# A change to a kernel

A Trainium2 kernel in raw Bass. Each change is traced through the code before it is run; then its result is given, and at the end why.

## The inputs

The reference program's inputs, by name, type and shape:

~~~text
x: float32 [4, 512, 256]
ctx_2048: float32 [4, 1024, 512]
mask_S_fk1: float32 [512]
mask_S_fk0: float32 [512]
L0_xattn_Wq: float32 [256, 1024]
L0_xattn_Wk: float32 [512, 1024]
L0_xattn_Wv: float32 [512, 1024]
L0_xattn_Wo: float32 [1024, 256]
L0_xattn_bo: float32 [256]
L0_xattn_token_indices_A: int32 [2]
L0_xattn_token_indices_B: int32 [2]
L1_xattn_wq: float32 [256, 256]
L1_xattn_wk: float32 [512, 64]
L1_xattn_wv: float32 [512, 64]
L1_xattn_wo: float32 [256, 256]
L1_xattn_norm_w: float32 [256]
L2_xattn_Wq: float32 [256, 1024]
L2_xattn_Wk: float32 [512, 1024]
L2_xattn_Wv: float32 [512, 1024]
L2_xattn_Wo: float32 [1024, 256]
L2_xattn_bo: float32 [256]
L2_xattn_token_indices_A: int32 [2]
L2_xattn_token_indices_B: int32 [2]
L3_xattn_Wq: float32 [256, 1024]
L3_xattn_Wk: float32 [512, 1024]
L3_xattn_Wv: float32 [512, 1024]
L3_xattn_Wo: float32 [1024, 256]
L3_xattn_bo: float32 [256]
L3_xattn_token_indices_A: int32 [2]
L3_xattn_token_indices_B: int32 [2]
~~~

## The kernel

This version passes the check below. Parts that the changes do not touch are left out, as marked.

~~~python
from contextlib import ExitStack
import concourse.bass as bass
from concourse import mybir
ALU = mybir.AluOpType
ACT = mybir.ActivationFunctionType
F32 = mybir.dt.float32
F16 = mybir.dt.float16
I32 = mybir.dt.int32
AX_X = mybir.AxisListType.X
P = 128
B, TQ, C = 4, 512, 256
TK, CT = 1024, 512
CQ, CK, KT, QT = C // P, CT // P, TK // P, TQ // P
LAYERS, PAIRS, HD, GD = 4, 8, 64, 16
STARTS = (0, PAIRS * B, (PAIRS + 4) * B, (2 * PAIRS + 4) * B)
N = (3 * PAIRS + 4) * B
GROUPED = 1
G0, G1 = STARTS[1], STARTS[2]
GH = 4
GV = 32
WIDE = (0, 2, 3)
HALF = 512
RING = 6
SUPPRESS = 20.0
EPS = 1e-5
# ... lines 26 to 29 left out
WQ0, WK0, WV0 = 0, CQ * P, (CQ + CK) * P
GK0 = 2 * CQ * P
WCOLS = WV0 + CK * P
BIG = 3.0e38
NONE = 4096
N_CONST = 9
FLAG_LO, FLAG_M, FLAG_GQ, FLAG_GK, FLAG_EPS, FLAG_GM, FLAG_G1 = range(7)
ADDS = KT - 1
def layer_of(p):
    return max(n for n in range(LAYERS) if p >= STARTS[n])
def grouped(p):
    return G0 <= p < G1
# ... lines 42 to 51 left out
def units(p):
    return KT * wides(p) + 2 * KT * groups(p)
def queries(p):
    return wides(p) + 2 * groups(p)
def values_before(p):
    return 2 * wides(p) + 2 * min(groups(p), B)
def has_values(p):
    return not G0 + B <= p < G1
def loads_before(w):
    return 3 * w - min(max(w - G0 // B, 0), (G1 - G0) // B)
# ... lines 62 to 69 stand in the diff
def late_queries(s):
    return s in (G0 - 2, G0 - 1)
# ... lines 72 to 77 stand in the diff
    users = []
    def then(kind, p, bank=None):
        users.append((kind, p, (1 - users[-1][2] if users else 0) if bank is None else bank))
# ... lines 81 to 126 stand in the diff
            then("out0", s - 1, 1)
            then("out1", s - 1, 1)
        else:
            then("k0", s + 2, 1)
            then("sum", s - 1, 0)
        then("k1", s + 2, 1)
        then("pv", s, 0)
# ... lines 134 to 137 left out
        then("q0", s + 2, 1)
        if has_values(s + 1) and grouped(s + 1):
            then("v1", s + 1, 1)
        if grouped(s + 2):
# ... lines 142 to 147 stand in the diff
            then("v1", s + 1, 1)
            then("nm0", s + 1, 1)
    return users
def reaches(eng, sem, value):
    if value > 0:
        eng.wait_ge(sem, value)
def build(nc, a, out):
    with ExitStack() as ctx:
        def sb(name, shape, dt):
            return ctx.enter_context(nc.sbuf_tensor(name, shape, dt))
        def sem(name):
            return ctx.enter_context(nc.semaphore(name))
        x32 = sb("x32", [P, CQ, B * TQ], F32)
        xh = sb("xh", [P, CQ, B * TQ], F16)
        xl = sb("xl", [P, CQ, B * TQ], F16)
# ... lines 163 to 181 left out
        rinv = sb("rinv", [P, TQ], F32)
        o_h = sb("o_h", [P, TQ], F16)
        o_l = sb("o_l", [P, TQ], F16)
        nmx = sb("nmx", [P, 2, QT, 2], F32)
        nm_w = sb("nm_w", [P, QT, 2, HD], F16)
        nmg = sb("nmg", [P, 2, QT, GH], F32)
        q_part = sb("q_part", [P, TQ], F16)
        sel = sb("sel_sb", [P, P], F32)
        sq = sb("sq", [P, CQ, TQ], F32)
        v_rms = sb("v_rms", [P, TQ], F32)
        y_rms = sb("y_rms", [P, TQ], F32)
        iota = sb("iota_sb", [P, TK], F16)
        ident = sb("ident_sb", [P, P], F16)
        ones = sb("ones_sb", [P, HD], F32)
        mean = sb("mean_sb", [P, P], F32)
        bias_q = sb("bias_q", [P, TQ], F16)
        flags = sb("flags_sb", [P, 7], F32)
        tok_f = sb("tok_f", [P, 3, 4], F32)
        bo = sb("bo_sb", [P, 3 * CQ], F32)
        norm_w = sb("norm_w_sb", [P, CQ], F32)
        stage = [pt[:, 2 * i:2 * i + 2, :].rearrange("p a n -> p (a n)").rearrange("p (c k) -> p c k", c=CK)
                 for i in range(3)]
        STAGE_OF = (0, 1, 2, 0, 1, 2, 1, 2)
        LAST_IN_STAGE = (3, 6, 7)
        tok_i = y_rms[:, 0:12].bitcast(I32).rearrange("p (w t) -> p w t", w=3)
        tok_w = v_rms[:, 0:12].rearrange("p (w t) -> p w t", w=3)
        nmg_w = ext_q[:].rearrange("p a n -> p (a n)").rearrange("p (t h n) -> p t h n", t=QT, h=GH)
        nmg_min = nmx[:].rearrange("p a t h -> p (a t h)")
        spare = bias_m[:].rearrange("p t k -> p (t k)")
        wv_raw = spare[:, 0:1024].bitcast(F32)
# ... lines 212 to 218 stand in the diff
        ps_sm = ctx.enter_context(nc.psum_tensor("ps_sm", [P, 2, HALF], F32))
        ps_j = ctx.enter_context(nc.psum_tensor("ps_j", [P, 2, HALF], F32))
# ... lines 221 to 229 left out
        s_wo_h = sem("s_wo_h")
        s_wo_l = sem("s_wo_l")
        s_init = sem("s_init")
        s_ext_k = sem("s_ext_k")
        s_dve = sem("s_dve")
        s_act = sem("s_act")
        s_pool = sem("s_pool")
        s_xs = sem("s_xs")
        s_k = sem("s_k")
        s_k_h = sem("s_k_h")
        s_k_l = sem("s_k_l")
        s_q = sem("s_q")
# ... lines 242 to 246 left out
        s_max = sem("s_max")
# ... lines 248 to 264 left out
        s_x = sem("s_x")
        s_bias = sem("s_bias")
        s_bias_sb = sem("s_bias_sb")
        s_sq = sem("s_sq")
# ... lines 269 to 274 stand in the diff
        s_pv = sem("s_pv")
        s_g_o = sem("s_g_o")
# ... lines 277 to 284 left out
        def bank(kind, p):
            return ps_j[:, place[kind, p], :]
# ... lines 287 to 291 left out
        def maxima_in(p, u):
            late = G0 < p <= G1 or p == G0 and u >= KT
# ... lines 294 to 299 stand in the diff
        @block.sync
        def _(sp):
# ... lines 302 to 308 left out
            def load_w(w):
                layer, q = layer_of_set(w), w - STARTS[layer_of_set(w)] // B
# ... lines 311 to 320 left out
            def load_wo(w):
                layer, q = layer_of_set(w), w - STARTS[layer_of_set(w)] // B
                reaches(sp, s_wo_l, w)
                sp.dma_start(wo_raw[:], a[f"wo{layer}"][q * P:(q + 1) * P, :]).then_inc(s_wo_in, 16)
            def load_group_values():
                sp.wait_ge(s_max, units(G0))
# ... lines 327 to 357 left out
        def _(pool):
            G = nc.gpsimd
            chain = [0]
            def link(ins):
                chain[0] += 1
                ins.then_inc(s_pool, 1)
                pool.wait_ge(s_pool, chain[0])
            def split_x(layer, b):
                if layer == 0:
                    pool.wait_ge(s_x_in[b], 16)
                    pool.wait_ge(s_const, 16 * (N_CONST - 1))
                else:
# ... lines 370 to 389 stand in the diff
                pool.wait_ge(s_exp, n + 1)
                if kt == 1:
                    reaches(pool, s_sum, p - 1)
                    if G1 <= p < G1 + 2:
                        pool.wait_ge(s_pv, KT * (groups(p) + p - G1 - 1))
                    first = pt[:, (n - 1) % RING, :]
                else:
                    pool.wait_ge(s_acc, ADDS * wides(p) + kt - 1)
                    first = total
                G.tensor_tensor(total, first, pt[:, n % RING, :], ALU.add).then_inc(s_acc, 1)
            def column_of_ones(p, half):
                pool.wait_ge(s_v_sb, values_before(p) + 1 + half)
                v = values_of(p)[:, half * 4:half * 4 + 4, :].rearrange("p k (g c) -> p k g c", c=GV)
                G.memset(v[:, :, :, GD:GD + 1], 1.0).then_inc(s_ones, 1)
            def normalize(p):
# ... lines 405 to 410 left out
                G.tensor_tensor(o, o, rinv[:], ALU.mult).then_inc(s_o, 1)
            def output_lo(p):
                pool.wait_ge(s_o_h, p + 1)
                reaches(pool, s_out, 2 * p)
                G.tensor_tensor(o_l[:], o_un[:, p % 2, :], o_h[:], ALU.subtract).then_inc(s_o_l, 1)
            for s in range(-2, N + 1):
                now, far, past = 0 <= s < N, 0 <= s + 2 < N, 0 <= s - 1
                summing = now and not grouped(s)
                if far and layer_of(s + 2) != GROUPED and s + 2 - STARTS[layer_of(s + 2)] < B:
# ... lines 420 to 427 stand in the diff
                    add(s, 2)
                if past:
# ... lines 430 to 439 stand in the diff
                    column_of_ones(s + 1, 1)
        @block.tensor
        def _(pe):
            MM = nc.tensor.matmul
            filled = [0]
            def take(kind, p):
# ... lines 446 to 449 left out
                if earlier:
                    before, m, _ = earlier[-1]
                    if before == "pvb":
                        pe.wait_ge(s_o_un, wides(m) + 1)
                    elif before == "pv":
# ... lines 455 to 462 stand in the diff
                        pe.wait_ge(s_k_l, 2 * m + 1 + int(before[1]))
                    elif before == "pva":
                        pe.wait_ge(s_pva_sb, wides(m) + 1)
                    elif before in ("out0", "out1"):
                        pe.wait_ge(s_x, 2 * m + 1 + int(before[3]))
                    elif before in ("nm0", "nm1"):
                        if grouped(m):
                            pe.wait_ge(s_tile, 2 * groups(m) + 1 + int(before[2]))
# ... lines 471 to 474 left out
                    else:
                        pe.wait_ge(s_q_l, queries(m) + 1 + int(before[1]))
# ... lines 477 to 483 left out
            def project_k(p, half, part=None):
                b, r, w = batch_of(p), set_of(p) % 2, GK0 if grouped(p) else WK0
                keys = slice(half * HALF, (half + 1) * HALF)
                if part != 1:
                    pe.wait_ge(s_w_l, set_of(p) + 1)
                    pe.wait_ge(s_ctx_l, 2 * b + half + 1)
                    take(f"k{half}", p)
                chunks = range(CK) if part is None else range(2 * part, 2 * part + 2)
                done = products(
                    bank(f"k{half}", p),
                    [(w_h[:, r, w + c * P:w + (c + 1) * P], w_l[:, r, w + c * P:w + (c + 1) * P],
                      ctx_h[:, b, c, keys], ctx_l[:, b, c, keys]) for c in chunks], part != 1, part != 0)
                if part != 0:
                    done.then_inc(s_k, 1)
            def project_q(p, tile):
                b, r, n = batch_of(p), set_of(p) % 2, 2 * P if grouped(p) else P
                pe.wait_ge(s_xs, B * layer_of(p) + b + 1)
                dst = take(f"q{tile}", p)
                cols = [slice(WQ0 + c * n + tile * P, WQ0 + c * n + (tile + 1) * P) for c in range(CQ)]
                products(dst, [(w_h[:, r, cols[c]], w_l[:, r, cols[c]], of_batch(xh, b)[:, c], of_batch(xl, b)[:, c])
                               for c in range(CQ)]).then_inc(s_q, 1)
            def project_v(p, half):
# ... lines 506 to 512 left out
                for k in range(4):
                    kt = slice((half * 4 + k) * P, (half * 4 + k + 1) * P)
# ... lines 515 to 518 left out
            def project_out(p, c):
                pe.wait_ge(s_o_l, p + 1)
                pe.wait_ge(s_wo_l, set_of(p) + 1)
                dst = take(f"out{c}", p)
                cc = slice(c * P, (c + 1) * P)
                products(dst, [(wo_h[:, cc], wo_l[:, cc], o_h[:], o_l[:])]).then_inc(s_out, 1)
            def maxima(p, u):
                r = p % 3
                if grouped(p):
                    t, half, tile = u // 4, u // 2 % 2, u % 2
                    pe.wait_ge(s_k_l, 2 * p + 1 + half)
                    pe.wait_ge(s_q_l, queries(p) + 1 + tile)
                else:
                    t, half, tile = u // 2, u % 2, 0
                    pe.wait_ge(s_k_h, 2 * p + 1 + half)
                    pe.wait_ge(s_q_h, queries(p) + 1)
                if p == G0 and KT <= u < KT + 2:
                    pe.wait_ge(s_exp, units(G0))
                elif p == G1 + 1 and u == 0:
                    pe.wait_ge(s_exp, units(G1))
                elif G0 < p <= G1 or p == G0 and u >= KT:
                    pe.wait_ge(s_max, units(p) + u - 1)
                else:
                    reaches(pe, s_max, units(p) + u)
                dst = maxima_in(p, u)
                for h in range(2):
                    d = slice(h * HD, (h + 1) * HD)
                    last = MM(dst[:, h, :], queries_in(p, tile)[d, t * P:(t + 1) * P],
                              k_h[d, r, half * HALF:(half + 1) * HALF], start=True, stop=True)
                last.then_inc(s_max_mm, 1)
# ... lines 549 to 556 left out
            def scores(p, i):
                r, layer = p % 3, layer_of(p)
# ... lines 559 to 564 left out
                for side in range(2):
                    kt = 2 * i + side
# ... lines 567 to 574 left out
                for j in range(4):
                    kt, rows = 2 * i + j % 2, slice(32 * j, 32 * j + 32)
# ... lines 577 to 580 left out
            def group_scores(p, j):
                kt, tile, r = j // 2, j % 2, p % 3
# ... lines 583 to 605 left out
            def attend(p, part):
                pe.wait_ge(s_exp, units(p) + 4 * part + 4)
                pe.wait_ge(s_v_sb, values_before(p) + 1 + part)
                dst = take("pvb" if part else "pva", p)
                for k in range(4):
                    kt = part * 4 + k
                    for h in range(2):
                        last = MM(dst[h * HD:(h + 1) * HD, :], values_of(p)[:, kt, h * HD:(h + 1) * HD],
                                  pt[:, (units(p) + kt) % RING, h * TQ:(h + 1) * TQ], start=k == 0, stop=k == 3)
                last.then_inc(s_pvb if part else s_pva, 1)
            def sums(p):
                if grouped(p):
                    pe.wait_ge(s_g_o, groups(p) + 1)
                    MM(take("sum", p), sel[:], o_un[:, p % 2, :], start=True, stop=True).then_inc(s_sum, 1)
# ... lines 620 to 626 left out
            def mean_squares(b):
                pe.wait_ge(s_sq, b + 1)
                dst = take("ms", b)
                for c in range(CQ):
                    last = MM(dst, mean[:], sq[:, c, :], start=c == 0, stop=c == CQ - 1)
                last.then_inc(s_ms, 1)
            def bias_matrix(n):
                w, t, half = n // 8, n % 8 // 2, n % 2
                pe.wait_ge(s_ext_k, w + 1)
                buf = 1 if WIDE[w] == 2 else 0
                MM(take("bias", n), bias_q[0:32, t * P:(t + 1) * P], ext_k[0:32, buf, half * HALF:(half + 1) * HALF],
                   start=True, stop=True).then_inc(s_bias, 1)
            pe.wait_ge(s_const, 16 * (N_CONST - 1))
            pe.wait_ge(s_init, 1)
            def wide_slot(s):
                now, nxt, far, past = 0 <= s < N, 0 <= s + 1 < N, 0 <= s + 2 < N, 0 <= s - 1 < N
                unit = [0]
                def peak():
                    if nxt:
# ... lines 646 to 655 stand in the diff
                if past and not grouped(s - 1):
                    attend(s - 1, 1)
                if past:
# ... lines 659 to 673 left out
                if past:
                    project_out(s - 1, 1)
                score_block(3)
                if nxt and has_values(s + 1):
                    project_v(s + 1, 1)
# ... lines 679 to 696 stand in the diff
                sums(s - 1)
                maxima(s, 13)
                project_k(s + 2, 0, 1)
                maxima(s, 14)
                maxima(s, 15)
            def group_slot(s):
                first, last = s == G0, s == G1 - 1
                if first:
                    first_group_slot()
                for i in range(20 if last else 16):
                    if not last:
                        maxima(s + 1, i)
                    elif i < 16 and i % 2 == 0:
                        maxima(s + 1, i // 2)
                    if i >= 4:
# ... lines 712 to 718 stand in the diff
                    if i == 0 and s > G0 + 1:
# ... lines 720 to 730 stand in the diff
                        project_k(s + 2, 1, i - 8)
                    if i >= 8 and i % 2 == 0:
                        group_attend(s, i // 2 - 4)
                    if i == 10:
                        if has_values(s + 1) and not last:
                            project_v(s + 1, 0)
                        if early_bias(s) is not None:
                            bias_matrix(early_bias(s))
                    if i == 11:
                        project_q(s + 2, 0)
                    if i == 12 and has_values(s + 1) and not last:
# ... lines 742 to 747 stand in the diff
                        project_out(s - 1, 1)
                    if last and i == 17:
# ... lines 750 to 758 left out
                else:
                    wide_slot(s)
        @block.scalar
        def _(act):
            A = nc.scalar.activation
            chain = [0]
            def link(ins):
                chain[0] += 1
                ins.then_inc(s_act, 1)
                act.wait_ge(s_act, chain[0])
            def context_hi(n):
                act.wait_ge(s_ctx_in[STAGE_OF[n]], 16 * (1 + STAGE_OF[:n].count(STAGE_OF[n])))
                keys = slice(n % 2 * HALF, (n % 2 + 1) * HALF)
                A(ctx_h[:, n // 2, :, keys], stage[STAGE_OF[n]], ACT.Copy).then_inc(s_ctx_h, 1)
            def weights_hi(w):
                r = w % 2
                act.wait_ge(s_w_in, 16 * loads_before(w + 1))
                if w >= 2:
                    act.wait_ge(s_v, values_before(B * (w - 1)))
                    act.wait_ge(s_k, 2 * B * (w - 1))
                    act.wait_ge(s_q, queries(B * (w - 1)))
                if layer_of_set(w) == GROUPED:
# ... lines 781 to 784 left out
                    A(w_h[:, r, cc], w_raw[:, cc], ACT.Copy, scale=WS).then_inc(s_w_h, 1)
                else:
                    A(w_h[:, r], w_raw[:], ACT.Copy, scale=WS).then_inc(s_w_h, 1)
            def group_values_hi():
                act.wait_ge(s_wv_in, 16)
                A(wv_h, wv_raw, ACT.Copy, scale=WS).then_inc(s_wv_h, 1)
            def wo_hi(w):
                act.wait_ge(s_wo_in, 16 * (w + 1))
                reaches(act, s_out, 2 * B * w)
                A(wo_h[:], wo_raw[:], ACT.Copy, scale=WS).then_inc(s_wo_h, 1)
            def keys_hi(p, half):
# ... lines 796 to 798 left out
                if grouped(p):
                    A(k_l[:, r, keys], bank(f"k{half}", p), ACT.Identity, bias=flags[:, FLAG_G1:FLAG_G1 + 1],
                      scale=flags[:, FLAG_GK:FLAG_GK + 1]).then_inc(s_k_h, 1)
                else:
                    A(k_h[:, r, keys], bank(f"k{half}", p), ACT.Copy, scale=1 / WS).then_inc(s_k_h, 1)
            def queries_hi(p, tile=0):
                act.wait_ge(s_q, queries(p) + 1 + tile)
                if grouped(p):
                    act.wait_ge(s_q_l, queries(p) + tile)
                    A(q_part[:], bank(f"q{tile}", p), ACT.Copy, scale=flags[:, FLAG_GQ:FLAG_GQ + 1]).then_inc(s_q_h, 1)
                else:
                    reaches(act, s_st, units(p - 2))
                    A(q_h[:, p % 3, :], bank("q0", p), ACT.Copy, scale=QS).then_inc(s_q_h, 1)
            def values(p, half):
# ... lines 813 to 821 left out
                A(values_of(p)[:, half * 4:half * 4 + 4, :], bank(f"v{half}", p).rearrange("p (k d) -> p k d", k=4),
                  ACT.Copy, scale=VS / WS).then_inc(s_v_sb, 1)
            def exponentials(p, j):
                n = units(p) + j
                act.wait_ge(s_st, n + 1)
                if n >= RING:
                    q, k = owner(n - RING)
                    if grouped(q):
                        act.wait_ge(s_pv, KT * groups(q) + k // 2 + 1)
# ... lines 831 to 835 left out
                src = ps_sm[:] if grouped(p) else ps_st[:, j % 2]
                A(pt[:, n % RING, :], src.rearrange("p h q -> p (h q)"), ACT.Exp).then_inc(s_exp, 1)
            def sums_out(p):
                act.wait_ge(s_sum, p + 1)
                reaches(act, s_o, p)
                A(rinv[:], bank("sum", p), ACT.Copy).then_inc(s_sum_sb, 1)
            def first_half_out(p):
                act.wait_ge(s_pva, wides(p) + 1)
                reaches(act, s_o_l, p - 1)
                A(o_un[:, p % 2, :], bank("pva", p), ACT.Copy).then_inc(s_pva_sb, 1)
            def group_out(p):
                act.wait_ge(s_pv, KT * (groups(p) + 1))
                reaches(act, s_o_l, p - 1)
                A(o_un[:, p % 2, :], bank("pv", p), ACT.Copy).then_inc(s_g_o, 1)
            def columns_of_maxima(p):
                reaches(act, s_nm, queries(p))
                if grouped(p):
                    act.wait_ge(s_comb, groups(p) + 1)
                    act.wait_ge(s_st, units(G0))
                    A(nmg_w.rearrange("p t h n -> p (t h) n"),
                      nmg_min.unsqueeze(2).broadcast_to([P, QT * GH, HD]), ACT.Copy).then_inc(s_nm16, 1)
                else:
                    act.wait_ge(s_max, units(p) + KT)
# ... lines 859 to 861 left out
            def output_hi(p):
                act.wait_ge(s_o, p + 1)
                reaches(act, s_out, 2 * p)
                A(o_h[:], o_un[:, p % 2, :], ACT.Copy).then_inc(s_o_h, 1)
            def squares(b):
                act.wait_ge(s_x, 2 * (G0 - B + b) + 2)
                reaches(act, s_xs, B * GROUPED + b)
                A(sq[:], of_batch(x32, b), ACT.Square).then_inc(s_sq, 1)
# ... lines 870 to 885 stand in the diff
            context_hi(0)
            weights_hi(0)
            for n in range(1, 4):
# ... lines 889 to 894 stand in the diff
                if grouped(s - 1):
                    group_out(s - 1)
# ... lines 897 to 902 stand in the diff
                    group_values_hi()
                if past:
# ... lines 905 to 913 stand in the diff
                    output_hi(s - 1)
                if far:
# ... lines 916 to 929 stand in the diff
                    values(s + 1, 1)
                if late_queries(s):
                    queries_hi(s + 2)
# ... lines 933 to 947 stand in the diff
                    if i == 7 and not first:
                        group_out(s - 1)
                    if i == 8 and not first:
# ... lines 951 to 958 left out
                        exponentials(s, i - 4)
                    elif not first:
# ... lines 961 to 973 stand in the diff
                            values(s + 1, 0)
                        if early_bias(s) is not None:
                            bias_out(early_bias(s))
# ... lines 977 to 992 left out
        def _(dve):
            V = nc.vector
            chain = [0]
            def link(ins):
                chain[0] += 1
                ins.then_inc(s_dve, 1)
                dve.wait_ge(s_dve, chain[0])
# ... lines 1000 to 1003 left out
            def context_lo(n):
                dve.wait_ge(s_ctx_h, n + 1)
                keys = slice(n % 2 * HALF, (n % 2 + 1) * HALF)
                V.tensor_tensor(ctx_l[:, n // 2, :, keys], stage[STAGE_OF[n]], ctx_h[:, n // 2, :, keys],
                                ALU.subtract).then_inc(s_ctx_l, 1)
# ... lines 1009 to 1025 left out
            def token_rows(w, step):
# ... lines 1027 to 1041 left out
                elif step == 2:
                    last = V.scalar_tensor_tensor(own_t, iota[:], equal(1), own_t, ALU.is_equal, ALU.max)
                elif step == 3:
                    last = V.scalar_tensor_tensor(other_t, iota[:], equal(3), other_t, ALU.is_equal, ALU.max)
# ... lines 1046 to 1063 left out
            def maxima(p, u):
                dve.wait_ge(s_max_mm, units(p) + u + 1)
                src = maxima_in(p, u)
                if grouped(p):
                    t, half, tile = u // 4, u // 2 % 2, u % 2
                    if u == 0:
                        reaches(dve, s_comb, groups(p))
                    V.tensor_reduce(nmg[:, half, t, 2 * tile:2 * tile + 2], src, AX_X, ALU.max, negate=True
                                    ).then_inc(s_max, 1)
                    return
                t, half = u // 2, u % 2
                if u == 0:
                    reaches(dve, s_nm16, p)
                if half:
                    dve.wait_ge(s_max, units(p) + u)
                dve.wait_ge(s_bias_sb, 8 * WIDE.index(layer_of(p)) + u + 1)
                for h in range(2):
                    last = V.tensor_tensor_reduce(
                        out=src[:, h, :], in0=src[:, h, :], in1=bias_m[:, t, half * HALF:(half + 1) * HALF], scale=-1.0,
                        scalar=nmx[:, 0, t, h:h + 1] if half else BIG, op0=ALU.add, op1=ALU.min,
                        accum_out=nmx[:, half, t, h:h + 1])
                last.then_inc(s_max, 1)
            def both_halves(p):
                dve.wait_ge(s_max, units(p + 1))
# ... lines 1088 to 1090 left out
            def group_rows(p, tile):
                dve.wait_ge(s_nm, queries(p) + 1 + tile)
                q = queries_in(p, tile)
                V.scalar_tensor_tensor(q, bank(f"nm{tile}", p), flag(FLAG_GM), q, ALU.mult, ALU.add).then_inc(s_tile, 1)
            def extra_rows(p):
                dve.wait_ge(s_nm, queries(p) + 1)
# ... lines 1097 to 1099 left out
            def second_half(p):
# ... lines 1101 to 1103 left out
                V.tensor_tensor(o, bank("pvb", p), o, ALU.add).then_inc(s_o_un, 1)
            def reciprocal(p, part):
                dve.wait_ge(s_sum_sb, p + 1)
                r = rinv[:, part * 256:(part + 1) * 256]
                V.reciprocal(r, r).then_inc(s_rinv, 1)
            def add_out(p, c):
                dve.wait_ge(s_out, 2 * p + c + 1)
                reaches(dve, s_x, 2 * (p - B) + c + 1)
                xs = x32[:, c, batch_of(p) * TQ:(batch_of(p) + 1) * TQ]
                V.scalar_tensor_tensor(xs, bank(f"out{c}", p), 1 / (WS * VS), xs, ALU.mult, ALU.add).then_inc(s_x, 1)
# ... lines 1114 to 1125 stand in the diff
            dve.wait_ge(s_const, 16 * (N_CONST - 1))
            link(V.tensor_scalar(norm_w[:], norm_w[:], WS, None, ALU.mult))
            link(V.tensor_copy(tok_f[:], tok_i))
            link(V.tensor_scalar(tok_w, tok_f[:], 0.0, float(TK), ALU.is_lt, ALU.mult))
# ... lines 1130 to 1134 left out
            V.tensor_tensor(bias_q[:], mask_t, sq[:, 1, :], ALU.subtract).then_inc(s_init, 1)
# ... lines 1136 to 1143 left out
            def wide_slot(s):
                now, nxt, far, past = 0 <= s < N, 0 <= s + 1 < N, 0 <= s + 2 < N, 0 <= s - 1 < N
# ... lines 1146 to 1159 left out
                        token_rows(w, s - start)
                if past and not grouped(s - 1):
# ... lines 1162 to 1177 stand in the diff
                if far and not late_queries(s):
                    queries_lo(s + 2)
# ... lines 1180 to 1193 left out
            def group_slot(s):
                first, last = s == G0, s == G1 - 1
# ... lines 1196 to 1210 stand in the diff
                for i in range(16):
                    if i in (3, 4):
# ... lines 1213 to 1219 left out
                    if not last:
                        maxima(s + 1, i)
                    elif i % 2 == 0:
# ... lines 1223 to 1234 stand in the diff
                        reciprocal(s - 1, i // 2 - 4)
                if not last:
                    both_halves(s + 1)
                if not first:
                    add_out(s - 1, 0)
                if s % B == 0:
                    weights_lo(set_of(s) + 1)
                if last:
                    add_out(s - 1, 1)
                    extra_rows(s + 1)
            for s in range(-2, N + 1):
                if grouped(s):
                    group_slot(s)
                else:
                    wide_slot(s)
def constants(np):
    rows = np.arange(P)
    flags = np.zeros((P, 7), np.float32)
    flags[:, FLAG_LO] = np.isin(rows % 32, (1, 3))
    flags[:, FLAG_M] = rows % 32 == 4
    flags[:, FLAG_GQ] = GQS * (rows % HD // GD == 2)
    flags[:, FLAG_GK] = (rows % HD // GD == 1) / WS
    flags[:, FLAG_EPS] = EPS
    flags[:, FLAG_GM] = rows % HD == 3 * GD
    flags[:, FLAG_G1] = -1.0 * (rows % HD == 3 * GD)
    sel = (rows[:, None] == rows[None, :] // GV * GV + GD).astype(np.float32)
    iota = np.tile(np.arange(TK, dtype=np.float16), (P, 1))
    return {"ident": np.eye(P, dtype=np.float16), "flags": flags, "iota": iota, "sel": sel}
# ... lines 1263 to 1281 left out
    for i, layer in enumerate(WIDE):
# ... lines 1283 to 1302 left out
~~~

## The check

Each version is built for the chip and then run in the instruction-level simulator with its race detector on. The run must end, and the outputs must be finite and agree with the reference within bounds. A version can fail by a data race, a semaphore race, a deadlock, NaN or inf, wrong values, a read of memory that it has not written, or a refusal by the build. The simulator fills memory that was never written with NaN and refuses most reads of bytes that still belong to an earlier tile.

## Change 1, to the kernel above

~~~diff
--- before.py
+++ after.py
@@ -62,8 +62,6 @@
 def owner(n):
     p = max(q for q in range(n // KT + 1) if units(q) <= n)
     return p, n - units(p)
-def first_of_wide(p):
-    return p in (STARTS[i] for i in WIDE)
 def rms_batch(s):
     b = s - (G0 - 2)
     return b if 0 <= b < B else None
@@ -72,6 +70,10 @@
 def early_bias(s):
     i = s - (G1 - 2 - 7)
     return 8 + i if 0 <= i < 8 else None
+def last_bias(s, gap, after):
+    if after and gap < 0:
+        s, gap = s - 1, 3
+    return 16 + 2 * gap + after if s == STARTS[3] - 2 else None
 def added(kt):
     return max(kt, 1)
 def bank_users():
@@ -81,46 +83,59 @@
     for s in range(-2, N + 1):
         now, nxt, far, past = 0 <= s < N, 0 <= s + 1 < N, 0 <= s + 2 < N, 0 <= s - 1 < N
         if not grouped(s):
+            def bias(gap, after):
+                if last_bias(s, gap, after) is not None:
+                    then("bias", last_bias(s, gap, after))
+            bias(-1, 1)
             if rms_batch(s) is not None:
-                then("ms", rms_batch(s))
-            if past:
-                if not grouped(s - 1):
-                    then("pvb", s - 1)
-                then("sum", s - 1)
-            if far:
-                then("k0", s + 2)
+                then("ms", rms_batch(s), 0)
+                then("pvb", s - 1, 1)
+                then("sum", s - 1, 1)
+                then("k0", s + 2, 1)
+            else:
+                if past:
+                    if not grouped(s - 1):
+                        then("pvb", s - 1)
+                    then("sum", s - 1)
+                if far:
+                    then("k0", s + 2)
+            bias(0, 0)
+            bias(0, 1)
             if nxt and has_values(s + 1):
                 then("v0", s + 1)
             if far:
                 then("k1", s + 2)
                 if not late_queries(s):
                     then("q0", s + 2)
+            bias(1, 0)
+            bias(1, 1)
             if past:
                 then("out0", s - 1)
             if now:
                 then("pva", s)
             if past:
                 then("out1", s - 1)
+            bias(2, 0)
+            bias(2, 1)
             if nxt and has_values(s + 1):
                 then("v1", s + 1)
             if late_queries(s):
                 then("q0", s + 2)
                 then("q1", s + 2)
-            if far and first_of_wide(s + 2):
+            if s == -2:
                 for i in range(8):
-                    then("bias", 8 * WIDE.index(layer_of(s + 2)) + i)
+                    then("bias", i)
             if nxt and not grouped(s + 1):
                 then("nm0", s + 1)
+            bias(3, 0)
             continue
         if s == G0:
-            then("ms", rms_batch(s), 1)
             then("pvb", s - 1, 0)
             then("k0", s + 2, 1)
             then("sum", s - 1, 0)
+            then("ms", rms_batch(s), 1)
         elif s > G0 + 1:
             then("out1", s - 2, 1)
-        else:
-            then("ms", rms_batch(s), 1)
         then("nm0", s, 1)
         then("nm1", s, 1)
         if s == G0:
@@ -142,6 +157,8 @@
             then("q1", s + 2, 1)
         if s > G0:
             then("out0", s - 1, 1)
+        else:
+            then("ms", rms_batch(s + 1), 1)
         if s == G1 - 1:
             then("out1", s - 1, 1)
             then("v0", s + 1, 1)
@@ -212,7 +229,6 @@
         wv_h = spare[:, 1024:1536]
         wv_l = spare[:, 1536:2048]
         mask_t = sq[:, 0, :]
-        t_rms = sq[:, 0, :]
         own_t = sq[:].rearrange("p c t -> p (c t)").bitcast(F16)[:, 0:TK]
         other_t = sq[:].rearrange("p c t -> p (c t)").bitcast(F16)[:, TK:2 * TK]
         ps_st = ctx.enter_context(nc.psum_tensor("ps_st", [P, 2, 2, TQ], F32))
@@ -269,6 +285,7 @@
         s_ms = sem("s_ms")
         s_ms_sb = sem("s_ms_sb")
         s_rsqrt = sem("s_rsqrt")
+        s_xn_h = sem("s_xn_h")
         s_xn = sem("s_xn")
         s_comb = sem("s_comb")
         s_tile = sem("s_tile")
@@ -294,6 +311,8 @@
             return ps_st[:, u % 2] if late else ps_sm[:]
         def queries_in(p, tile):
             return (q_l if tile else q_h)[:, p % 3, :]
+        def means_of(b):
+            return bank("ms", b) if b < 2 else v_rms[:]
         def of_batch(t, b):
             return t[:, :, b * TQ:(b + 1) * TQ]
         block = ctx.enter_context(nc.Block())
@@ -370,20 +389,18 @@
                     done = STARTS[layer] - B + b
                     pool.wait_ge(s_x, 2 * done + 2)
                     pool.wait_ge(s_q, queries(done + 1))
-                if layer == GROUPED:
-                    pool.wait_ge(s_xn, b + 1)
-                    src = sq[:]
-                else:
-                    src = of_batch(x32, b)
+                src = of_batch(x32, b)
                 link(G.tensor_scalar(of_batch(xh, b), src, 1.0, None, ALU.mult))
-                last = G.tensor_tensor(of_batch(xl, b), src, of_batch(xh, b), ALU.subtract)
-                if layer != GROUPED:
-                    link(last)
-                    w = WIDE.index(layer)
-                    for c in range(CQ):
-                        xb = x32[:, c, b * TQ:(b + 1) * TQ]
-                        last = G.tensor_scalar(xb, xb, bo[:, w * CQ + c:w * CQ + c + 1], None, ALU.add)
+                link(G.tensor_tensor(of_batch(xl, b), src, of_batch(xh, b), ALU.subtract))
+                w = WIDE.index(layer)
+                for c in range(CQ):
+                    xb = x32[:, c, b * TQ:(b + 1) * TQ]
+                    last = G.tensor_scalar(xb, xb, bo[:, w * CQ + c:w * CQ + c + 1], None, ALU.add)
                 last.then_inc(s_xs, 1)
+            def normed_lo(b):
+                pool.wait_ge(s_xn_h, b + 1)
+                pool.wait_ge(s_q, queries(G0 - B + b + 1))
+                G.tensor_tensor(of_batch(xl, b), sq[:], of_batch(xh, b), ALU.subtract).then_inc(s_xs, 1)
             def add(p, kt):
                 n = units(p) + kt
                 total = acc[:, p % 2, :]
@@ -420,8 +437,8 @@
                     split_x(layer_of(s + 2), batch_of(s + 2))
                 if summing:
                     add(s, 1)
-                if rms_batch(s) is not None and grouped(s):
-                    split_x(GROUPED, rms_batch(s))
+                if s == G0 + 1:
+                    normed_lo(rms_batch(s))
                 if past:
                     normalize(s - 1)
                 if summing:
@@ -430,10 +447,12 @@
                     output_lo(s - 1)
                 if summing:
                     add(s, 3)
-                if rms_batch(s) is not None and not grouped(s):
-                    split_x(GROUPED, rms_batch(s))
                 if summing:
-                    for kt in range(4, KT):
+                    add(s, 4)
+                if rms_batch(s) is not None and s <= G0:
+                    normed_lo(rms_batch(s))
+                if summing:
+                    for kt in range(5, KT):
                         add(s, kt)
                 if grouped(s + 1) and has_values(s + 1):
                     column_of_ones(s + 1, 0)
@@ -455,8 +474,10 @@
                         pe.wait_ge(s_g_o, groups(m) + 1)
                     elif before == "sum":
                         pe.wait_ge(s_sum_sb, m + 1)
+                    elif before == "ms" and m < 2:
+                        pe.wait_ge(s_xn, m + 1)
                     elif before == "ms":
-                        pe.wait_ge(s_ms_sb, m + 1)
+                        pe.wait_ge(s_ms_sb, m - 1)
                     elif before in ("v0", "v1"):
                         pe.wait_ge(s_v_sb, values_before(m) + 1 + int(before[1]))
                     elif before in ("k0", "k1"):
@@ -646,10 +667,14 @@
                         maxima(s + 1, unit[0])
                         unit[0] += 1
                 def score_block(i):
+                    if i and last_bias(s, i - 1, 0) is not None:
+                        bias_matrix(last_bias(s, i - 1, 0))
                     peak()
                     if now:
                         scores(s, i)
                     peak()
+                    if last_bias(s, i - 1, 1) is not None:
+                        bias_matrix(last_bias(s, i - 1, 1))
                 score_block(0)
                 if rms_batch(s) is not None:
                     mean_squares(rms_batch(s))
@@ -679,18 +704,19 @@
                 if late_queries(s):
                     project_q(s + 2, 0)
                     project_q(s + 2, 1)
-                if far and first_of_wide(s + 2):
+                if s == -2:
                     for i in range(8):
-                        bias_matrix(8 * WIDE.index(layer_of(s + 2)) + i)
+                        bias_matrix(i)
                 if nxt and not grouped(s + 1):
                     rows_of_maxima(s + 1, 0)
+                if last_bias(s, 3, 0) is not None:
+                    bias_matrix(last_bias(s, 3, 0))
             def first_group_slot():
                 s = G0
                 maxima(s, 8)
                 maxima(s, 9)
-                mean_squares(rms_batch(s))
+                attend(s - 1, 1)
                 maxima(s, 10)
-                attend(s - 1, 1)
                 maxima(s, 11)
                 project_k(s + 2, 0, 0)
                 maxima(s, 12)
@@ -712,7 +738,7 @@
                         group_scores(s, i - 4)
                     elif not first:
                         group_scores(s - 1, 12 + i)
-                    if i == 0 and s == G0 + 1:
+                    if i == 0 and first:
                         mean_squares(rms_batch(s))
                     if i < 8 and i % 2 == 0 and not first:
                         group_attend(s - 1, 4 + i // 2)
@@ -720,11 +746,10 @@
                         project_out(s - 2, 1)
                     if i in (2, 3):
                         rows_of_maxima(s, i - 2)
-                    if i in (5, 6):
-                        if first:
-                            project_out(s - 1, i - 5)
-                        else:
-                            project_k(s + 2, 0, i - 5)
+                    if i in (6, 7) and first:
+                        project_out(s - 1, i - 6)
+                    if i in (5, 6) and not first:
+                        project_k(s + 2, 0, i - 5)
                     if i == 7 and not first:
                         sums(s - 1)
                     if i in (8, 9):
@@ -742,6 +767,8 @@
                         project_v(s + 1, 1)
                     if i == 13 and grouped(s + 2):
                         project_q(s + 2, 1)
+                    if i == 15 and first:
+                        mean_squares(rms_batch(s + 1))
                     if i == 15 and not first:
                         project_out(s - 1, 0)
                     if last and i == 16:
@@ -870,16 +897,22 @@
             def root_mean_squares(b):
                 act.wait_ge(s_ms, b + 1)
                 reaches(act, s_xn, b)
-                A(v_rms[:], bank("ms", b), ACT.Identity, bias=flags[:, FLAG_EPS:FLAG_EPS + 1]).then_inc(s_ms_sb, 1)
-                act.wait_ge(s_ms_sb, b + 1)
-                link(A(y_rms[:], v_rms[:], ACT.Ln))
+                if b >= 2:
+                    A(v_rms[:], bank("ms", b), ACT.Copy).then_inc(s_ms_sb, 1)
+                    act.wait_ge(s_ms_sb, b - 1)
+                link(A(y_rms[:], means_of(b), ACT.Ln, bias=flags[:, FLAG_EPS:FLAG_EPS + 1]))
                 A(y_rms[:], y_rms[:], ACT.Exp, scale=-0.5).then_inc(s_rsqrt, 1)
+            def normed_hi(b):
+                act.wait_ge(s_xn, b + 1)
+                act.wait_ge(s_q, queries(G0 - B + b + 1))
+                A(of_batch(xh, b), sq[:], ACT.Copy).then_inc(s_xn_h, 1)
             def bias_out(n):
                 w, t, half = n // 8, n % 8 // 2, n % 2
                 act.wait_ge(s_bias, n + 1)
-                reaches(act, s_max, units(STARTS[WIDE[w]]) if WIDE[w] != 2 else 0)
                 if WIDE[w] == 2:
                     act.wait_ge(s_v, values_before(G0 + B))
+                elif WIDE[w] == 3:
+                    act.wait_ge(s_max, units(STARTS[3] - 1) + n % 8 + 1)
                 A(bias_m[:, t, half * HALF:(half + 1) * HALF], bank("bias", n), ACT.Copy).then_inc(s_bias_sb, 1)
             act.wait_ge(s_const, 16 * (N_CONST - 1))
             act.wait_ge(s_init, 1)
@@ -889,6 +922,9 @@
                 context_hi(n)
             def wide_slot(s):
                 now, nxt, far, past = 0 <= s < N, 0 <= s + 1 < N, 0 <= s + 2 < N, 0 <= s - 1 < N
+                def bias(gap, after):
+                    if last_bias(s, gap, after) is not None:
+                        bias_out(last_bias(s, gap, after))
                 if s == -1:
                     for n in range(4, 8):
                         context_hi(n)
@@ -897,6 +933,7 @@
                 if now:
                     exponentials(s, 0)
                     exponentials(s, 1)
+                bias(-1, 1)
                 if rms_batch(s) is not None:
                     root_mean_squares(rms_batch(s))
                 if s == G0 - 1:
@@ -905,9 +942,11 @@
                     sums_out(s - 1)
                 if far:
                     keys_hi(s + 2, 0)
+                bias(0, 0)
                 if now:
                     exponentials(s, 2)
                     exponentials(s, 3)
+                bias(0, 1)
                 if nxt and has_values(s + 1):
                     values(s + 1, 0)
                 if past:
@@ -916,14 +955,20 @@
                     keys_hi(s + 2, 1)
                     if not late_queries(s):
                         queries_hi(s + 2)
+                bias(1, 0)
                 if now:
                     exponentials(s, 4)
                     exponentials(s, 5)
+                    bias(1, 1)
                     if s % B == 0 and set_of(s) + 1 < N // B:
                         weights_hi(set_of(s) + 1)
+                    if rms_batch(s) is not None:
+                        normed_hi(rms_batch(s))
                     first_half_out(s)
+                    bias(2, 0)
                     exponentials(s, 6)
                     exponentials(s, 7)
+                    bias(2, 1)
                 if nxt and not grouped(s + 1):
                     columns_of_maxima(s + 1)
                 if nxt and has_values(s + 1):
@@ -933,15 +978,15 @@
                     queries_hi(s + 2, 1)
                 if rms_batch(s + 1) is not None:
                     squares(rms_batch(s + 1))
-                if far and first_of_wide(s + 2):
+                bias(3, 0)
+                if s == -2:
                     for i in range(8):
-                        bias_out(8 * WIDE.index(layer_of(s + 2)) + i)
+                        bias_out(i)
                 if now and s % B == 0:
                     wo_hi(set_of(s))
             def group_slot(s):
                 first, last = s == G0, s == G1 - 1
                 if first:
-                    root_mean_squares(rms_batch(s))
                     sums_out(s - 1)
                     keys_hi(s + 2, 0)
                 for i in range(20 if last else 16):
@@ -961,13 +1006,15 @@
                         exponentials(s - 1, 12 + i)
                     if i == 0:
                         columns_of_maxima(s)
-                    if i == 1 and s == G0 + 1:
+                    if i == 1 and rms_batch(s) is not None:
                         root_mean_squares(rms_batch(s))
                     if i == (3 if first else 12):
                         output_hi(s - 1)
+                    if i == 7 and rms_batch(s) is not None:
+                        normed_hi(rms_batch(s))
                     if i == 7 and not first:
                         keys_hi(s + 2, 0)
-                    if i == 9 and first:
+                    if i == 10 and first:
                         squares(rms_batch(s + 1))
                     if i == 10:
                         if has_values(s + 1) and not last:
@@ -1114,12 +1161,12 @@
             def normed(b):
                 dve.wait_ge(s_rsqrt, b + 1)
                 dve.wait_ge(s_ms, b + 1)
-                link(V.tensor_tensor(t_rms, y_rms[:], y_rms[:], ALU.mult))
-                link(V.tensor_tensor(t_rms, t_rms, v_rms[:], ALU.mult))
-                link(V.tensor_scalar(t_rms, t_rms, -0.5, 1.5, ALU.mult, ALU.add))
-                link(V.tensor_tensor(y_rms[:], t_rms, y_rms[:], ALU.mult))
+                ms = means_of(b)
+                link(V.scalar_tensor_tensor(ms, ms, EPS, y_rms[:], ALU.add, ALU.mult))
+                link(V.scalar_tensor_tensor(ms, ms, -0.5, y_rms[:], ALU.mult, ALU.mult))
+                link(V.scalar_tensor_tensor(ms, ms, 1.5, y_rms[:], ALU.add, ALU.mult))
                 for c in range(CQ):
-                    last = V.tensor_tensor(sq[:, c, :], of_batch(x32, b)[:, c], y_rms[:], ALU.mult)
+                    last = V.tensor_tensor(sq[:, c, :], of_batch(x32, b)[:, c], ms, ALU.mult)
                 last.then_inc(s_xn, 1)
             V.memset(ones[:], 1.0)
             V.memset(mean[:], 1.0 / C)
@@ -1162,16 +1209,18 @@
                     second_half(s - 1)
                 if s == G0 - 1:
                     group_values_lo()
-                if past:
+                if rms_batch(s) is not None:
+                    normed(rms_batch(s))
+                elif past:
                     reciprocal(s - 1, 0)
                 peak()
                 if far:
                     keys_lo(s + 2, 0)
                 peak()
+                if rms_batch(s) is not None:
+                    reciprocal(s - 1, 0)
                 if past:
                     reciprocal(s - 1, 1)
-                if rms_batch(s) is not None:
-                    normed(rms_batch(s))
                 if far:
                     keys_lo(s + 2, 1)
                 peak()
@@ -1196,15 +1245,9 @@
                 if first:
                     maxima(s, 8)
                     maxima(s, 9)
-                    maxima(s, 10)
                     second_half(s - 1)
-                    maxima(s, 11)
-                    normed(rms_batch(s))
-                    maxima(s, 12)
-                    reciprocal(s - 1, 0)
-                    maxima(s, 13)
-                    reciprocal(s - 1, 1)
-                    maxima(s, 14)
+                    for u in range(10, 15):
+                        maxima(s, u)
                     keys_lo(s + 2, 0)
                     maxima(s, 15)
                     both_halves(s)
@@ -1223,12 +1266,14 @@
                         maxima(s + 1, i // 2)
                     if i == 0 and s > G0 + 1:
                         add_out(s - 2, 1)
-                    if i == 3 and s == G0 + 1:
+                    if i in (0, 2) and first:
+                        reciprocal(s - 1, i // 2)
+                    if i == 5 and rms_batch(s) is not None:
                         normed(rms_batch(s))
                     if i == 5 and (s - 1) % B == 0:
                         wo_lo(set_of(s - 1))
-                    if i in (6, 7) and first:
-                        add_out(s - 1, i - 6)
+                    if i in (7, 8) and first:
+                        add_out(s - 1, i - 7)
                     if i == 7 and not first:
                         keys_lo(s + 2, 0)
                     if i in (8, 10) and not first:
~~~

### Trace

1. Diff in order.
- `first_of_wide` leaves; `last_bias` arrives (biases 16..23).
- `bank_users`: `ms`, `pvb`, `sum`, `k0` get fixed banks in slots 30 and 31; `ms` moves in the group slots; bias entries spread out.
- `t_rms` leaves; `s_xn_h` and `means_of` arrive.
- Pool: `split_x` is wide-only, `normed_lo` writes xl, adds reordered.
- PE: `take` waits on `s_xn` or `s_ms_sb`; `bias_matrix`, `mean_squares`, `attend`, `project_out` move.
- ACT: `root_mean_squares` reads PSUM for b<2, `normed_hi` writes xh, `bias_out` has a new `s_max` wait.
- DVE: `normed` works in place in `ms`; `reciprocal`, `second_half`, `add_out` move.

2. Numbers. STARTS = (0, 32, 48, 80), N = 112, G0 = 32, G1 = 48. `rms_batch` gives 0..3 at s = 30..33. `last_bias` acts at s = 78: gap 0 gives 16, 17; gap 1 gives 18, 19; gap 2 gives 20, 21; (3, 0) gives 22. At s = 79, (-1, 1) maps to gap 3 of 78, giving 23. Layer 2's batch 8..15 stays with `early_bias`, and batch 0..7 with `s == -2`. All 24 appear once.

3. Does PE order match the list at s = 78? `score_block(1)` issues 16, units 2 and 3, then 17; the list has `k0`, 16, 17, `v0`. Block 2 gives 18, 19 before `out0`; block 3 gives 20, 21 between `out1` and `v1`; 22 follows `nm0`; 23 follows block 0 of slot 79, before `pvb`. The orders agree.

4. Is `bias_m` overwritten while layer 2 still reads it? `maxima(79, u)` reads tile (u//2, u%2), and `bias_out(16+u)` writes the same tile after `s_max` reaches `units(STARTS[3] - 1) + n % 8 + 1`, which is that unit's completion. First u=0, middle u=4 (n=20), last u=7 (n=23) all match. `maxima(80, u)` waits `s_bias_sb` for 16+u+1.

5. Can these waits form a cycle? 16 takes `sum`'s bank (needs `s_sum_sb`), 17 takes `k0`'s (needs `keys_lo(80,0)`), 18 takes `k1`'s, 19 takes `q0`'s, 20 takes `pva`'s, 21 takes `out1`'s. For n=20 ACT needs unit 4, issued in block 2, while PE is at the head of block 3. For n=18 PE needs `keys_lo(80,1)`, which DVE issues before the peak needing block 2. Bias 23 takes the `nm0` bank and `pvb` the bank of 22. The DVE peaks and the token step ahead of `second_half` are partly left out; the printed order shows no wait there on bias 16. No cycle in the printed lines.

6. Slot 30 banks: ms 0, pvb 1, sum 1, k0 1, then v0 0, k1 1, out0 0, pva 1, out1 0, v1 1, q0 0, q1 1, nm0 0. The mean sits in bank 0 until v0 takes it, and that take runs `pe.wait_ge(s_xn, m + 1)`. `s_xn` comes from DVE's last read of `ms`, after its own `s_rsqrt` wait, so ACT's `Ln` read is covered as well. Bank 1 belongs to others meanwhile, so no bank conflict.

7. Does holding bank 0 stall anybody in a ring? PE issues mean, pvb, sum, k0, block 1, then v0. DVE's `second_half(29)` needs pvb, issued before v0; `normed(0)` needs ACT's Exp, which follows exponentials 0 and 1. ACT's `sums_out` follows. k0 waits for `s_sum_sb`, which does not need DVE's `reciprocal`. Slot 31 repeats with ms on bank 0 after nm0(31). No ring.

8. Operands and arithmetic. `scalar_tensor_tensor(ms, ms, EPS, y, ALU.add, ALU.mult)` has one PSUM input and an fp32 PSUM output; the final `tensor_tensor` has x32 in SBUF and ms in PSUM. The Trainium skill's PSUM page allows VectorE one PSUM tensor input and 4-byte PSUM writes. The value: (v+e)y, then -0.5(v+e)y², then (1.5 - 0.5(v+e)y²)y, the same Newton step as before. EPS now enters in `Ln` as bias and in the first DVE line, once each.

9. `s_ms_sb` counts: b=2 gives 1, b=3 gives 2. ACT waits `b - 1` and PE waits `m - 1`, which match. `v_rms` is reused for b=3 only after `reaches(act, s_xn, 3)`.

10. xh, xl and sq. `normed_hi(b)` waits `s_xn` b+1 and `s_q` of `queries(29+b)`, so the layer 0 reads of xh by p = 28+b are over. `normed_lo(b)` waits `s_xn_h`, then increments `s_xs` to 5+b, exactly what `project_q(32+b)` waits for. `squares(b)` waits `s_xs` 4+b, so Pool's and ACT's reads of sq in batch b-1 are finished. DVE rewrites sq only after `s_ms`.

11. Is every `normed_lo` issued once? Slots 30, 31, 32 by `s <= G0`; slot 33 by `s == G0 + 1`. Pool at slot 30 first does add 4, whose exponential precedes ACT's `normed_hi`; adds 5..7 follow. Every add 1..7 remains. ACT waits at `normed_hi` for `s_xn` and `s_q`, never for those adds.

12. Slot 32. List: pvb 0, k0 1, sum 0, ms(2) 1, nm0 1, nm1 1, out0, out1, k1. PE: attend after unit 9, k0 part 0, sums, k0 part 1, then mean at i=0, nm at 2 and 3, out at 6 and 7, k1 from 8: same order. ms(2) waits `keys_lo(34,0)`, which DVE does before its loop. nm0 waits `s_ms_sb` 1, from ACT i=1. DVE `second_half` after units 8 and 9 needs pvb; PE's unit 10 needs `s_max` for unit 8.

13. Moved outputs: at i=7 out1 needs `add_out(31,0)`, which DVE issues after `maxima(33,7)`; PE issues that unit first in i=7. k1 at i=8 needs `add_out(31,1)`, behind `maxima(33,8)`, also issued first. ACT `output_hi` at i=3 needs reciprocals from DVE i=0 and i=2, neither waiting on ACT past i=0.

14. ms(3): list puts it last in slot 32 on bank 1; PE issues it at i=15, after q1 at 13. `squares(3)` at ACT i=10 needs `s_x` 64 (DVE i=8) and `s_xs` 7: `normed(2)` DVE i=5, `normed_hi(2)` ACT i=7, then Pool behind `output_lo(31)`. In slot 33 nm0 waits `s_ms_sb` 2 from ACT i=1; `project_q(35)` at i=11 needs `s_xs` 8, fed by DVE i=5, ACT i=7 and Pool's first group action. Closed.

15. Forecast: no fault found. The riskiest new access is DVE's in-place mean in ps_j bank 0 during slots 30 and 31, closed by `pe.wait_ge(s_xn, m + 1)`. The residual doubt is the left-out DVE lines near the token rows and peaks, against the earlier bias 16. A pass is expected.

Verdict before the run: it passes the check (chance of passing: 84 in 100).

### Result

The version passed the check. It also gave the right result on a Trainium2 chip.

## Why change 1 passed

A near version deadlocked:

~~~text
DeadlockException: Deadlock detected!
simulate(): machine quiescent with 14 timeline(s) still parked — deadlock:
  Core 0: PE waits for DVE, DVE waits for ACT, ACT waits for PE.
  Core 0: PE is stuck at I-12268 (Matmult, kernel.py:635): s_xn (Sem154) is 0 and must be >= 1. DVE I-45295 (TensorTensor, kernel.py:1144) would add 1, but comes 18 instructions after I-45271, where DVE is stuck; 3 more instructions would add to it.
  Core 0: DVE is stuck at I-45271 (Reciprocal, kernel.py:1130): s_sum_sb (Sem142) is 29 and must be >= 30. ACT I-38072 (Activation, kernel.py:853) would add 1, but comes 1 instruction after I-38071, where ACT is stuck; 82 more instructions would add to it.
[cut]
~~~

From that version to this one (the hunks that bear on the fault; 26 others are left out):

~~~diff
--- before.py
+++ after.py
@@ -84,16 +84,20 @@
         now, nxt, far, past = 0 <= s < N, 0 <= s + 1 < N, 0 <= s + 2 < N, 0 <= s - 1 < N
         if not grouped(s):
-            if rms_batch(s) is not None:
-                then("ms", rms_batch(s))
             def bias(gap, after):
                 if last_bias(s, gap, after) is not None:
                     then("bias", last_bias(s, gap, after))
             bias(-1, 1)
-            if past:
-                if not grouped(s - 1):
-                    then("pvb", s - 1)
-                then("sum", s - 1)
-            if far:
-                then("k0", s + 2)
+            if rms_batch(s) is not None:
+                then("ms", rms_batch(s), 0)
+                then("pvb", s - 1, 1)
+                then("sum", s - 1, 1)
+                then("k0", s + 2, 1)
+            else:
+                if past:
+                    if not grouped(s - 1):
+                        then("pvb", s - 1)
+                    then("sum", s - 1)
+                if far:
+                    then("k0", s + 2)
             bias(0, 0)
             bias(0, 1)
@@ -1185,5 +1210,7 @@
                 if s == G0 - 1:
                     group_values_lo()
-                if past:
+                if rms_batch(s) is not None:
+                    normed(rms_batch(s))
+                elif past:
                     reciprocal(s - 1, 0)
                 peak()
@@ -1191,8 +1218,8 @@
                     keys_lo(s + 2, 0)
                 peak()
+                if rms_batch(s) is not None:
+                    reciprocal(s - 1, 0)
                 if past:
                     reciprocal(s - 1, 1)
-                if rms_batch(s) is not None:
-                    normed(rms_batch(s))
                 if far:
                     keys_lo(s + 2, 1)
~~~

The easiest place to break is slot 30, where DVE now works on the mean in place in PSUM. Its bank stays held until `s_xn`, DVE's last step, whereas the kernel before released it at ACT's copy (`s_ms_sb`).

The near version placed `then("ms", rms_batch(s))`, `pvb` and `sum` by alternation, so `sum` fell on the mean's bank. Its DVE ran `reciprocal(s - 1, 0)` ahead of `normed`. The message shows the ring. PE waits for `s_xn` >= 1, likely at the `sum` matmul. DVE sits in `Reciprocal` on `s_sum_sb` >= 30 with 29 reached, 18 instructions before the `TensorTensor` that would raise `s_xn`. ACT, which would raise `s_sum_sb`, waits for PE.

Here `then("ms", rms_batch(s), 0)` and `then("sum", s - 1, 1)` separate the two, so `v0` is the next user of bank 0 and the first to wait on `s_xn`. DVE also runs `normed(rms_batch(s))` before either reciprocal. By the printed code either edit alone seems to open this ring (not run).

The rule comes from the code and the message: a bank's release must not depend on work queued behind its next user's result.

The trace in hindsight. The forecast was right. Steps 6 and 7 decided it: bank 0 is kept from `sum`, and `normed(0)` needs `pvb`, the mean and ACT's Exp, all issued before `v0`. Recounted: 16 to 23 map to slots 78 and 79, `squares(3)` needs `s_x` 64 and `s_xs` 7, and `project_q(35)` needs `s_xs` 8; all agree. Step 5 rests partly on left-out DVE lines (the peaks and token rows); the run settles for the simulator that they form no ring, and that doubt in step 15 goes with it.

To carry over. When a change keeps a PSUM bank in use for longer, find that bank's next user on the PE queue. Check that the engine which frees the bank does not first wait, in its own order, for that user's result or for anything queued behind it.
